# Expert-tile pipeline of the joint phase: row prefetch and transpose moved ahead into the previous tile, PSUM bank reassigned, piece schedule shortened

A Trainium2 kernel in raw Bass, reviewed for correctness before it was run.

## The reference

~~~python
import numpy as np
import jax
import jax.numpy as jnp
def _softmax(x, axis=-1):
    return jax.nn.softmax(x, axis=axis)
def _gelu(x):
    return jax.nn.gelu(x, approximate=True)
def _silu(x):
    return jax.nn.silu(x)
def _sigmoid(x):
    return jax.nn.sigmoid(x)
def _layernorm(x, axis=-1, eps=1e-05):
    m = jnp.mean(x, axis=axis, keepdims=True)
    v = jnp.var(x, axis=axis, keepdims=True)
    return (x - m) / jnp.sqrt(v + eps)
def _scatter_add(tgt, idx, src, axis=0):
    return tgt.at[idx].add(src)
def _segment_sum(src, seg, n):
    return jax.ops.segment_sum(src, seg, n)
kernel_name = 'mk_recurrent_d1_jaxref_r4_bf5041'
def setup_inputs(seed: int=0):
    np.random.seed(seed)
    _w = jnp.asarray
    def _L0_attn_setup():
        import jax, jax.numpy as jnp
        import numpy as np
        D_MODEL = 256
        H = 4
        DK = 128
        DV = 64
        EPS = 1e-05
        SCALE = DK ** (-0.5)
        def _delta_rule(q, k, v, beta):
            b = q.shape[0]
            qt = jnp.moveaxis(q, 1, 0)
            kt = jnp.moveaxis(k, 1, 0)
            vt = jnp.moveaxis(v, 1, 0)
            bt = jnp.moveaxis(beta, 1, 0)
            S0 = jnp.zeros((b, H, DK, DV), q.dtype)
            def step(S, inp):
                q_t, k_t, v_t, b_t = inp
                pred = jnp.einsum('bhk,bhkv->bhv', k_t, S)
                delta = (v_t - pred) * b_t[..., None]
                S = S + k_t[..., :, None] * delta[..., None, :]
                o_t = jnp.einsum('bhk,bhkv->bhv', q_t, S)
                return (S, o_t)
            _, o = jax.lax.scan(step, S0, (qt, kt, vt, bt))
            return jnp.moveaxis(o, 0, 1)
        key = jax.random.key(seed)
        ks = jax.random.split(key, 8)
        w = lambda k, i, o: jax.random.normal(k, (i, o), jnp.float32) * 2.0 ** (-2.5) * (6.0 / (i + o)) ** 0.5 * 2
        return {'x': jax.random.normal(ks[0], (2, 1024, D_MODEL), jnp.float32), 'Wq': w(ks[1], D_MODEL, H * DK), 'Wk': w(ks[2], D_MODEL, H * DK), 'Wv': w(ks[3], D_MODEL, H * DV), 'Wb': w(ks[4], D_MODEL, H), 'Wg': w(ks[5], D_MODEL, H * DV), 'Wo': w(ks[6], H * DV, D_MODEL), 'norm_w': jnp.ones((DV,), jnp.float32)}
    _L0_attn_in = _L0_attn_setup()
    def _L0_ffn_setup():
        import jax, jax.numpy as jnp
        import numpy as np
        B, T, D, E = (4, 256, 256, 8)
        HD = 4 * D
        key = jax.random.key(seed)
        k1, k2, k3, k4 = jax.random.split(key, 4)
        std = 0.5 * D ** (-0.5)
        bound = 3.0 ** 0.5 * std
        x = jax.random.normal(k1, (B, T, D), dtype=jnp.float32)
        router_w = jax.random.normal(k2, (E, D), dtype=jnp.float32) * 0.02
        expert_fc = jax.random.uniform(k3, (E, D, HD), dtype=jnp.float32, minval=-bound, maxval=bound)
        expert_proj = jax.random.normal(k4, (E, D, HD), dtype=jnp.float32) * 0.02
        return {'x': x, 'router_w': router_w, 'expert_fc': expert_fc, 'expert_proj': expert_proj}
    _L0_ffn_in = _L0_ffn_setup()
    _d = {'L0_attn_x': _L0_attn_in['x'], 'L0_attn_Wq': _L0_attn_in['Wq'], 'L0_attn_Wk': _L0_attn_in['Wk'], 'L0_attn_Wv': _L0_attn_in['Wv'], 'L0_attn_Wb': _L0_attn_in['Wb'], 'L0_attn_Wg': _L0_attn_in['Wg'], 'L0_attn_Wo': _L0_attn_in['Wo'], 'L0_attn_norm_w': _L0_attn_in['norm_w'], 'L0_ffn_router_w': _L0_ffn_in['router_w'], 'L0_ffn_expert_fc': _L0_ffn_in['expert_fc'], 'L0_ffn_expert_proj': _L0_ffn_in['expert_proj']}
    _x0 = _d['L0_attn_x']
    _d['L0_attn_x'] = jax.random.normal(jax.random.fold_in(jax.random.key(seed), 1), (2, 2048, 256), dtype=_x0.dtype)
    del _x0
    return _d
def reference(L0_attn_x, L0_attn_Wq, L0_attn_Wk, L0_attn_Wv, L0_attn_Wb, L0_attn_Wg, L0_attn_Wo, L0_attn_norm_w, L0_ffn_router_w, L0_ffn_expert_fc, L0_ffn_expert_proj):
    def _L0_attn_ref(x, Wq, Wk, Wv, Wb, Wg, Wo, norm_w):
        import jax, jax.numpy as jnp
        import numpy as np
        D_MODEL = 256
        H = 4
        DK = 128
        DV = 64
        EPS = 1e-05
        SCALE = DK ** (-0.5)
        def _delta_rule(q, k, v, beta):
            b = q.shape[0]
            qt = jnp.moveaxis(q, 1, 0)
            kt = jnp.moveaxis(k, 1, 0)
            vt = jnp.moveaxis(v, 1, 0)
            bt = jnp.moveaxis(beta, 1, 0)
            S0 = jnp.zeros((b, H, DK, DV), q.dtype)
            def step(S, inp):
                q_t, k_t, v_t, b_t = inp
                pred = jnp.einsum('bhk,bhkv->bhv', k_t, S)
                delta = (v_t - pred) * b_t[..., None]
                S = S + k_t[..., :, None] * delta[..., None, :]
                o_t = jnp.einsum('bhk,bhkv->bhv', q_t, S)
                return (S, o_t)
            _, o = jax.lax.scan(step, S0, (qt, kt, vt, bt))
            return jnp.moveaxis(o, 0, 1)
        b, n, _ = x.shape
        q = (x @ Wq).reshape(b, n, H, DK)
        k = (x @ Wk).reshape(b, n, H, DK)
        v = (x @ Wv).reshape(b, n, H, DV)
        beta = jax.nn.sigmoid(x @ Wb)
        k = k * jax.lax.rsqrt(jnp.sum(k * k, axis=-1, keepdims=True) + 1e-12)
        q = q * SCALE
        o = _delta_rule(q, k, v, beta)
        g = (x @ Wg).reshape(b, n, H, DV)
        o = o * jax.lax.rsqrt(jnp.mean(o * o, axis=-1, keepdims=True) + EPS) * norm_w
        o = o * (g * jax.nn.sigmoid(g))
        return o.reshape(b, n, H * DV) @ Wo
    def _L0_ffn_ref(x, router_w, expert_fc, expert_proj):
        import jax, jax.numpy as jnp
        import numpy as np
        B, T, D, E = (4, 256, 256, 8)
        HD = 4 * D
        logits = jnp.einsum('btd,ed->bte', x, router_w)
        probs = jax.nn.softmax(logits, axis=-1)
        expert_ids = jnp.argmax(probs, axis=-1)
        mask = jax.nn.one_hot(expert_ids, E, dtype=x.dtype)
        h = jnp.einsum('btd,edh->ebth', x, expert_fc)
        h = jnp.square(jax.nn.relu(h))
        out_e = jnp.einsum('ebth,edh->ebtd', h, expert_proj)
        output = jnp.einsum('ebtd,bte->btd', out_e, mask)
        return output
    x = L0_attn_x
    xn = _layernorm(x, axis=-1)
    s = _L0_attn_ref(xn, L0_attn_Wq, L0_attn_Wk, L0_attn_Wv, L0_attn_Wb, L0_attn_Wg, L0_attn_Wo, L0_attn_norm_w)
    g = _silu(_L0_ffn_ref(xn, L0_ffn_router_w, L0_ffn_expert_fc, L0_ffn_expert_proj))
    x = x + s * g
    return x
_drawn_inputs = setup_inputs
def setup_inputs(seed=0):
    import zlib
    import numpy as np
    out = dict(_drawn_inputs(seed))
    spreads = {'L0_attn_norm_w': (1.0, 0.6)}
    factors = {'L0_attn_Wq': 2.696,
     'L0_attn_Wk': 2.7,
     'L0_attn_Wv': 2.707,
     'L0_attn_Wb': 8.0,
     'L0_attn_Wg': 2.802,
     'L0_attn_Wo': 2.697,
     'L0_ffn_router_w': 2.906,
     'L0_ffn_expert_fc': 2.989,
     'L0_ffn_expert_proj': 2.72}
    for name, (base, spread) in spreads.items():
        noise = np.random.default_rng([zlib.crc32(name.encode()), seed]).standard_normal(out[name].shape)
        drawn = base * np.exp(spread * noise) if base else spread * noise
        out[name] = jnp.asarray(drawn.astype(out[name].dtype))
    for name, factor in factors.items():
        out[name] = (out[name] * factor).astype(out[name].dtype)
    return out
~~~

## The kernel before

This version passed the check below.

Parts that the change does not touch are left out, as marked.

~~~python
from contextlib import ExitStack
import concourse.bass as bass
from concourse import mybir
from concourse.alu_op_type import AluOpType as ALU
ACT = mybir.ActivationFunctionType
AX_X = mybir.AxisListType.X
F32 = mybir.dt.float32
F16 = mybir.dt.float16
I32 = mybir.dt.int32
U32 = mybir.dt.uint32
P = 128
B, N, D = 2, 2048, 256
H, DK, DV = 4, 128, 64
E, HD = 8, 1024
KC = D // P
NCH = N // P
NQ = B * NCH
NS = B * H
HC = HD // P
NT = NQ + E - 1
NTP = NT + 1
LEVELS = [2, 4, 8, 16, 32, 64]
SCALE = DK ** -0.5
LN_EPS, RMS_EPS, K_EPS = 1e-5, 1e-5, 1e-12
class Signal:
    def __init__(self, sem, ahead=0):
        self.sem, self.ahead = sem, ahead
class Step:
    def __init__(self, eng, number):
        self.eng = eng
        self.plus1 = eng.snap(number + 1)
        self.plus2 = eng.snap(number + 2)
    def this(self, *signals):
        for s in signals:
            self.eng.wait_ge(s.sem, self.plus2 if s.ahead else self.plus1)
    def last(self, *signals):
        for s in signals:
            assert s.ahead
            self.eng.wait_ge(s.sem, self.plus1)
class Levels:
    def __init__(self, eng, number, n=len(LEVELS)):
        self.eng = eng
        self.values = [eng.snap(number * n + l + 1) for l in range(n)]
    def at(self, l, *sems):
        for s in sems:
            self.eng.wait_ge(s, self.values[l])
def build_program(nc, x, wq, wk, wvg, wbr, wo, norm_w, fc, pj, out):
    with ExitStack() as ctx:
        def sb(name, shape, dt=F32):
            return ctx.enter_context(nc.sbuf_tensor(name, shape, dt))
        def sem(name):
            return ctx.enter_context(nc.semaphore(name))
        def signal(name, ahead=0):
            return Signal(sem(name), ahead)
        def scratch(name, shape, dt=F32):
            return nc.dram_tensor(name, shape, dt, kind="Internal").ap()
        xnT_d = scratch("xnT_d", [NQ + B, P, KC * P])
        sorted_x_d = scratch("sorted_x_d", [NTP * P, D])
        sorted_y_d = scratch("sorted_y_d", [NT * P, D])
        s_d = scratch("s_d", [NQ, P, D])
        fc_sb = sb("fc_sb", [P, E, KC, HD])
        pj_sb = sb("pj_sb", [P, E, HC, D])
        x_all = pj_sb[:, E // 2:, :, :].rearrange("p e c d -> p (e c) d")
        wq_sb = sb("wq_sb", [P, KC, H * DK])
# ... lines 65 to 68 left out
        nw_sb = sb("nw_sb", [P, 1])
        ident = sb("ident", [P, P])
        ident16 = sb("ident16", [P, P], F16)
        pair_neg = sb("pair_neg", [P, P // 2])
# ... lines 73 to 82 left out
        pos = sb("pos", [P, NQ], I32)
        tile_e = sb("tile_e", [1, NT], I32)
        psum = [ctx.enter_context(nc.psum_tensor(f"bank{i}", [P, 512], F32)) for i in range(8)]
        work = ExitStack()
        with work:
            def tmp(name, shape, dt=F32):
                return work.enter_context(nc.sbuf_tensor(name, shape, dt))
# ... lines 90 to 106 left out
            ends = tmp("ends", [P, E + 1])
            tile_row = tmp("tile_row", [1, NT])
            tile_ef = tmp("tile_ef", [1, NT])
            posf = tmp("posf", [P, NQ])
            up_half = tmp("up_half", [P, NQ * H])
            x_in = [sem(f"x_in{k}") for k in range(NCH // 4)]
            w_in, experts_in = sem("w_in"), sem("experts_in")
            scattered = sem("scattered")
            consts = sem("consts")
# ... lines 116 to 133 left out
            with nc.Block() as block:
                @block.sync
                def _(sp):
# ... lines 137 to 146 left out
                    sp.wait_ge(zeroed, 1)
                    with sp.Fori(0, NTP // 4) as j:
                        sp.dma_start(
                            sorted_x_d.rearrange("(j p r) d -> j p (r d)", p=P, r=4)[bass.ds(j, 1)].rearrange("a p n -> (a p) n"),
# ... lines 151 to 153 left out
                    with sp.Fori(0, NCH) as i:
                        st = Step(sp, i)
                        for b in range(B):
                            st.this(xnT_sb[b])
# ... lines 158 to 162 left out
                def _(pool):
# ... lines 164 to 175 left out
                    c(pool.memset(o_eps[:], RMS_EPS / SCALE ** 2))
                    c(pool.memset(ident[:], 0.0))
                    select(ident[:], 0, 1, [[-1, P]], ALU.not_equal, 1.0)
                    c(pool.tensor_copy(ident16[:], ident[:]))
                    c(pool.memset(pair_neg[:], 0.0))
                    select(pair_neg[:], 0, 1, [[-2, P // 2]], ALU.not_equal, -1.0)
# ... lines 182 to 188 left out
                    for k, s in enumerate(LEVELS):
                        m = lvl_mask[:, k, :].rearrange("p (n c) -> p n c", c=s)
                        select(m, -s, 1, [[-2 * s, P // 2 // s], [0, s]], ALU.is_ge)
                        select(m, 2 * s - 1, -1, [[2 * s, P // 2 // s], [0, s]], ALU.is_ge)
                    c(pool.iota(tile_row[:], [[P, NT]], base=0, channel_multiplier=0,
                                allow_small_or_imprecise_dtypes=True))
                    c(pool.iota(prefer[:], [[-1, E]], base=E, channel_multiplier=0,
# ... lines 196 to 293 left out
                def _(act):
# ... lines 295 to 299 left out
                    with act.Fori(0, NCH) as i:
                        st = Step(act, i)
                        out16 = act.snap(16 * i + 16)
                        for b in range(B):
                            st.this(xnT_ps[b])
                            act.wait_ge(xnT_out[b], out16)
                            st.last(lg_ps[b])
                            act.copy(xnT_t[b][:].rearrange("p k n -> p (k n)"), psum[b][:, 0:KC * P]).then_inc(xnT_sb[b].sem, 1)
                    for b in range(B):
                        act.wait_ge(lg_sb[b].sem, NCH + 1)
# ... lines 310 to 315 left out
                def _(pe):
# ... lines 317 to 320 left out
                    def transpose_tiles(i):
                        st = Step(pe, i)
                        for b in range(B):
                            st.this(xn_done[b])
                            st.last(xnT_sb[b])
                            for k in range(KC):
                                ins = pe.transpose(psum[b][:, k * P:(k + 1) * P], xn_t[b][:, k, :], ident[:])
                            ins.then_inc(xnT_ps[b].sem, 1)
                    def tile_logits(i):
                        st = Step(pe, i)
                        for b in range(B):
                            st.this(xnT_sb[b])
                            st.last(lg_sb[b])
                            for k in range(KC):
                                ins = pe.matmul(psum[2 + b][:, 0:H + E], xnT_t[b][:, k, :], wbr_sb[:, k, :],
# ... lines 336 to 347 left out
        with work:
            def tmp(name, shape, dt=F32):
                return work.enter_context(nc.sbuf_tensor(name, shape, dt))
# ... lines 351 to 355 left out
            XT = [tmp(f"XT_{z}", [P, NS, P], F16) for z in "hl"]
            PT = [tmp(f"PT_{z}", [P, NS, P], F16) for z in "hl"]
            Pm = tmp("Pm", [P, NS, P // 2], F16)
            M = tmp("M", [P, NS, P], F16)
            Z = tmp("Z", [P, NS, P], F16)
# ... lines 361 to 377 left out
            s_sb = og[:].rearrange("p (b h) n -> p b (h n)", b=B)
            xs = tmp("xs", [P, D])
            xsT = tmp("xsT", [P, KC, P])
            r_sb = tmp("r_sb", [P, HD])
            hT = tmp("hT", [P, HC, P])
            y_sb = tmp("y_sb", [P, D])
            def g(name):
# ... lines 385 to 403 left out
            og1, og_ok = g("og1"), g("og_ok")
            ogTp, ogT_ok, sp_, s_ok = g("ogTp"), g("ogT_ok"), g("sp_"), g("s_ok")
            s_out, s_zero = sem("s_out"), sem("s_zero")
            rows_in, y_out = sem("rows_in"), sem("y_out")
            xsTp, xsT_ok, yp, y_ok = g("xsTp"), g("xsT_ok"), g("yp"), g("y_ok")
            hp, relu_ok, rTp, sq_ok = (gb(n) for n in ("hp", "relu_ok", "rTp", "sq_ok"))
            def h4(t, b):
                return t[:, H * b:H * (b + 1), :]
            def bank4(k):
                return psum[k][:].rearrange("p (h n) -> p h n", h=H)
            def half4(k):
                return psum[k][:, 0:H * DV].rearrange("p (h n) -> p h n", h=H)
            def bank8(k):
                return psum[k][:].rearrange("p (h n) -> p h n", h=NS)
            def evens(t, s, odd=0):
                return t.rearrange("p h (n two c) -> p h n two c", two=2, c=s)[:, :, :, odd, :]
            Q_BANK, O_BANK, S_BANK = 2, 3, 4
            VG_BANK = PT_BANK = [4, 2]
            XS_BANK = Y_BANK = 5
            H_BANK = [6, 7]
            TILES_PER_STEP = 3
            PIECES = 1 + 1 + 2 * KC + 2 + HC + 1
            FIRST_JOINT = NCH - NT // TILES_PER_STEP
            def steps(eng, step, before_tiles=None):
                step(0, True, False, False)
                with eng.Fori(1, FIRST_JOINT) as i:
                    step(i, True, True, False)
                if before_tiles:
                    before_tiles()
                with eng.Fori(FIRST_JOINT, NCH) as i:
                    step(i, True, True, True)
                step(NCH, False, True, False)
            def first_tile(i):
                return TILES_PER_STEP * (i - FIRST_JOINT)
            with nc.Block() as block:
                @block.sync
                def _(sp):
                    sp.sem_inc(s_out, 16 * B)
                    sp.sem_inc(y_out, 16)
                    def load_chunk(i):
                        for b in range(B):
                            sp.dma_start(xt[b][:].rearrange("p k n -> p (k n)"),
                                         xnT_d[bass.ds(2 * i + b, 1)].rearrange("a p n -> p (a n)")).then_inc(xt_in[b], 16)
                    def load_rows(j):
                        sp.dma_start(xs[:], sorted_x_d.rearrange("(j p) d -> j p d", p=P)[bass.ds(j, 1)]
                                     .rearrange("a p n -> p (a n)")).then_inc(rows_in, 16)
                    def store_s(i):
                        Step(sp, i).this(s_ok)
                        for b in range(B):
                            sp.dma_start(s_d[bass.ds(2 * i + b, 1)].rearrange("a p n -> p (a n)"),
                                         s_sb[:, b, :]).then_inc(s_out, 16)
                    load_chunk(0)
                    Step(sp, 0).this(*VGp)
                    load_chunk(1)
                    for i in range(1, FIRST_JOINT):
                        Step(sp, i).this(*VGp)
                        load_chunk(i + 1)
                        store_s(i - 1)
                        if i == 1:
                            sp.wait_ge(scattered, 16 * NQ)
                            load_rows(0)
                            for e in range(E // 2, E):
                                sp.dma_start(pj_sb[:, e], pj[e].rearrange("(c p) n -> p c n", p=P)).then_inc(experts_in, 16)
                    with sp.Fori(FIRST_JOINT, NCH) as i:
                        Step(sp, i).this(*VGp)
                        load_chunk(i + 1)
                        store_s(i - 1)
                        for r in range(TILES_PER_STEP):
                            j = first_tile(i) + r
                            st = Step(sp, j)
                            st.this(xsTp)
                            load_rows(j + 1)
                            st.this(y_ok)
                            sp.dma_start(sorted_y_d.rearrange("(j p) d -> j p d", p=P)[bass.ds(j, 1)]
                                         .rearrange("a p n -> p (a n)"), y_sb[:]).then_inc(y_out, 16)
                    store_s(NCH - 1)
                    sp.wait_ge(s_out, 16 * B * (NCH + 1))
                    sp.wait_ge(y_out, 16 * (NT + 1))
                    for b in range(B):
                        sp.wait_ge(xt_in[b], 16 * (NCH + 1))
                    sp.wait_ge(rows_in, 16 * (NT + 1))
                @block.tensor
                def _(pe):
                    for s in (*VGp, *Kp, *Qp, *kTp, *Gp, *PTp, *M0p, *Fp, *Zp, KSp, Up, Op, dSp, ogTp, sp_,
                              xsTp, *hp, *rTp, yp):
                        pe.sem_inc(s.sem, 1)
                    def pairs(outp, lhs, rhs, start=True, stop=True):
                        pe.matmul(outp, lhs[0], rhs[0], start=start, stop=False)
                        pe.matmul(outp, lhs[0], rhs[1], start=False, stop=False)
                        return pe.matmul(outp, lhs[1], rhs[0], start=False, stop=stop)
                    def expert_tile(j):
                        st = Step(pe, j)
                        ex = pe.value_load(tile_e[0:1, bass.ds(j, 1)], min_val=0, max_val=E - 1)
                        pe.wait_ge(rows_in, pe.snap(16 * j + 16))
                        st.last(y_ok)
                        for k in range(KC):
                            ins = pe.transpose(psum[XS_BANK][:, k * P:(k + 1) * P], xs[:, k * P:(k + 1) * P], ident[:])
                        ins.then_inc(xsTp.sem, 1)
                        yield
                        yield
                        for n in range(2):
                            for k in range(KC):
                                if k == 0:
                                    st.this(xsT_ok)
                                    st.last(sq_ok[n])
                                ins = pe.matmul(psum[H_BANK[n]][:], xsT[:, k, :],
                                                fc_sb[:, bass.ds(ex, 1), k, n * 512:(n + 1) * 512].rearrange("p a n -> p (a n)"),
                                                start=(k == 0), stop=(k == KC - 1))
                                if k == KC - 1:
                                    ins.then_inc(hp[n].sem, 1)
                                yield
                        for n in range(2):
                            st.this(relu_ok[n])
                            for c in range(4):
                                ins = pe.transpose(psum[H_BANK[n]][:, c * P:(c + 1) * P],
                                                   r_sb[:, n * 512 + c * P:n * 512 + (c + 1) * P], ident[:])
                            ins.then_inc(rTp[n].sem, 1)
                            yield
                        for c in range(HC):
                            if c % 4 == 0:
                                st.this(sq_ok[c // 4])
                            ins = pe.matmul(psum[Y_BANK][:, 0:D], hT[:, c, :],
                                            pj_sb[:, bass.ds(ex, 1), c, :].rearrange("p a n -> p (a n)"),
                                            start=(c == 0), stop=(c == HC - 1))
                            if c == HC - 1:
                                ins.then_inc(yp.sem, 1)
                            yield
                        yield
                    def step(i, ahead, chain, tiles):
                        if ahead:
                            st, lv = Step(pe, i), Levels(pe, i)
                            in16 = pe.snap(16 * i + 16)
                        if chain:
                            sc = Step(pe, i - 1)
                        def pieces():
                            for r in range(TILES_PER_STEP):
                                yield from expert_tile(pe.snap(first_tile(i) + r))
                        rest = pieces() if tiles else iter(())
                        def experts(n):
                            for _ in range(n):
                                next(rest, None)
                        if chain:
                            sc.last(Sh_ok, Sl_ok)
                            sc.this(P32[0])
                            for h in range(NS):
                                kT = [kT16[:, h // H, z, h % H, :] for z in range(2)]
                                ins = pairs(bank8(S_BANK)[:, h, :], kT, [S16[z][:, h, :] for z in range(2)])
                            ins.then_inc(KSp.sem, 1)
                        if ahead:
                            for b in range(B):
                                pe.wait_ge(xt_in[b], in16)
                                st.last(dZf_ok[b])
                                for k in range(KC):
                                    ins = pe.matmul(psum[b][:], xt[b][:, k, :], wk_sb[:, k, :],
# ... lines 558 to 565 left out
                        def q_rows(b):
                            if b == 0:
                                st.last(P32[1])
                            else:
                                st.this(qh_ok[0], ql_ok[0])
# ... lines 571 to 575 left out
                        def vg_rows(b):
                            if b == 0:
                                st.last(P32[0], S32s)
                            else:
                                st.this(qh_ok[1], ql_ok[1])
# ... lines 581 to 587 left out
                        if chain:
                            sc.this(*Ph_ok, *Pl_ok, Uh_ok, Ul_ok)
                            sc.last(s_ok)
                            for h in range(NS):
                                U = [U16[z][:, h, :] for z in range(2)]
# ... lines 593 to 620 left out
                        if chain:
                            sc.this(og_ok)
                            for b in range(B):
                                for k in range(KC):
                                    ins = pe.transpose(psum[O_BANK][:, (b * KC + k) * P:(b * KC + k + 1) * P],
                                                       og[:, H * b + 2 * k:H * b + 2 * k + 2, :].rearrange("p h n -> p (h n)"),
                                                       ident[:])
                            ins.then_inc(ogTp.sem, 1)
                        if ahead:
# ... lines 630 to 677 left out
                                ins.then_inc(dZp[b], 1)
                            experts(2)
                        for b in range(B):
                            st.this(Xl_ok[b])
                            lv.at(len(LEVELS) - 1, dZ_ok[b])
                            for h in range(H):
                                o = bank4(b)[:, h, :]
                                pe.matmul(o, XT[1][:, H * b + h, :], M[:, H * b + h, :], start=True, stop=False)
                                ins = pe.matmul(o, XT[0][:, H * b + h, :], M[:, H * b + h, :], start=False, stop=True)
                            ins.then_inc(Fp[b].sem, 1)
                        experts(2)
                        for b in range(B):
                            st.this(F_ok[b])
                            for h in range(H):
                                ins = pe.matmul(bank4(b)[:, h, :], Fr[:, H * b + h, :], Z[:, H * b + h, :],
                                                start=True, stop=True)
                            ins.then_inc(Zp[b].sem, 1)
                        experts(PIECES * TILES_PER_STEP)
                    steps(pe, step, lambda: pe.wait_ge(experts_in, 16 * 2 * E))
                @block.scalar
                def _(act):
                    for s in (*ksq, *kT_ok, *qh_ok, *sig_ok, *M0_ok, *dZf_ok, osq, ogT_ok, s_ok,
                              xsT_ok, *relu_ok, *sq_ok, y_ok):
                        act.sem_inc(s.sem, 1)
                    for e in range(E):
                        act.dma_start(fc_sb[:, e], fc[e].rearrange("(k p) n -> p k n", p=P)).then_inc(experts_in, 16)
                    act.wait_ge(zero_rows, 16 * (NTP // 4 + 1))
                    for e in range(E // 2):
                        act.dma_start(pj_sb[:, e], pj[e].rearrange("(c p) n -> p c n", p=P)).then_inc(experts_in, 16)
                    def expert_tile(j):
                        st = Step(act, j)
                        st.this(xsTp)
                        st.last(*hp)
                        act.copy(xsT[:].rearrange("p k n -> p (k n)"), psum[XS_BANK][:, 0:KC * P]).then_inc(xsT_ok.sem, 1)
                        yield
                        yield
                        for n in range(2):
                            yield
                            st.this(hp[n])
                            st.last(rTp[n])
                            act.activation(r_sb[:, n * 512:(n + 1) * 512], psum[H_BANK[n]][:], ACT.Relu).then_inc(relu_ok[n].sem, 1)
                            yield
                        for n in range(2):
                            st.this(rTp[n])
                            st.last(yp)
                            act.activation(hT[:, 4 * n:4 * n + 4, :].rearrange("p c n -> p (c n)"), psum[H_BANK[n]][:],
                                           ACT.Square).then_inc(sq_ok[n].sem, 1)
                            yield
                        for _ in range(HC - 1):
                            yield
                        st.this(yp)
                        act.wait_ge(y_out, act.snap(16 * j + 16))
                        act.copy(y_sb[:], psum[Y_BANK][:, 0:D]).then_inc(y_ok.sem, 1)
                        yield
                        yield
                    def step(i, ahead, chain, tiles):
                        if ahead:
                            st, lv = Step(act, i), Levels(act, i)
                        if chain:
                            sc = Step(act, i - 1)
                        def pieces():
                            for r in range(TILES_PER_STEP):
                                yield from expert_tile(act.snap(first_tile(i) + r))
                        rest = pieces() if tiles else iter(())
                        def experts(n):
                            for _ in range(n):
                                next(rest, None)
                        if ahead:
                            for b in range(B):
                                st.this(Kp[b])
                                st.last(F_ok[b])
                                act.activation(h4(f32_t, b), bank4(b), ACT.Square).then_inc(ksq[b].sem, 1)
                        def q_hi(b):
                            st.this(Qp[b])
                            st.last(Op)
                            act.copy(h4(qT16[0], b), bank4(Q_BANK)).then_inc(qh_ok[b].sem, 1)
                        experts(1)
                        if ahead:
                            q_hi(0)
                        if chain:
                            sc.this(Op)
                            sc.last(oss_ok)
                            act.activation(osq_sb[:], bank8(O_BANK), ACT.Square, scale=DV ** -0.5).then_inc(osq.sem, 1)
                        experts(4)
                        if ahead:
                            for b in range(B):
                                st.this(kTp[b])
                                st.last(KSp)
                                act.copy(kT16[:, b].rearrange("p z h n -> p (z h n)"), psum[b][:].bitcast(F16)).then_inc(kT_ok[b].sem, 1)
                            q_hi(1)
                            experts(2)
                            for b in range(B):
                                st.this(VGp[b])
                                st.last(og1)
                                act.activation(h4(gate, b).rearrange("p h n -> p (h n)"), psum[VG_BANK[b]][:, H * DV:],
                                               ACT.Sigmoid).then_inc(sig_ok[b].sem, 1)
                        experts(2)
                        if chain:
                            sc.this(ogTp)
                            act.copy(ogT[:].rearrange("p b k n -> p (b k n)"), psum[O_BANK][:]).then_inc(ogT_ok.sem, 1)
                            sc.this(sp_)
                            act.copy(s_sb.rearrange("p b n -> p (b n)"), psum[O_BANK][:]).then_inc(s_ok.sem, 1)
                        if not ahead:
                            return
                        for b in range(B):
                            st.this(M0p[b])
                            act.copy(evens(h4(M, b), 1), half4(b).unsqueeze(3)).then_inc(M0_ok[b].sem, 1)
                        for l, s in enumerate(LEVELS):
                            experts(3)
                            for b in range(B):
                                lv.at(l, dZp[b])
                                act.copy(evens(h4(Z, b), s, 1), half4(b).rearrange("p h (n c) -> p h n c", c=s)).then_inc(dZ_ok[b], 1)
                            experts(2)
                        experts(2)
                        for b in range(B):
                            st.this(Zp[b])
                            act.copy(h4(Zf[1], b), bank4(b)).then_inc(dZf_ok[b].sem, 1)
                        experts(PIECES * TILES_PER_STEP)
                    steps(act, step)
                @block.vector
                def _(dve):
                    for s in (*kssum, *kn, *kh_ok, *ql_ok, *gate_ok, *Xh_ok, *P32, *Ph_ok,
                              *Z0_ok, *F_ok, R32, Rh_ok, Rl_ok, Uh_ok, Ul_ok, S32s, Sh_ok,
                              Sl_ok, oss_ok, og1):
                        dve.sem_inc(s.sem, 1)
                    dve.memset(S32[:], 0.0).then_inc(s_zero, 1)
                    for z in range(2):
                        dve.memset(S16[z][:], 0.0).then_inc(s_zero, 1)
                    dve.wait_ge(s_zero, 3)
                    def step(i, ahead, chain, tiles):
                        if ahead:
                            st, lv = Step(dve, i), Levels(dve, i)
                            kr, xp = Levels(dve, i, 3), Levels(dve, i, 2)
                            rt = root[:, bass.ds(2 * i, 2), :].rearrange("p b h -> p (b h)")
                        if chain:
                            sc = Step(dve, i - 1)
                            sc.this(KSp, *gate_ok)
                            sc.last(dSp)
                            dve.tensor_tensor(ru32[:], v_sb[:], bank8(S_BANK), ALU.subtract).then_inc(R32.sem, 1)
                            sc.this(R32)
# ... lines 818 to 829 left out
                        if ahead:
                            kr.at(2, krn_ok)
                            for b in range(B):
# ... lines 833 to 836 left out
                                st.this(kn[b])
                                st.last(dSp)
                                dve.tensor_copy(h4(k16[0], b), h4(f32_t, b)).then_inc(kh_ok[b].sem, 1)
                        def q_lo(b):
# ... lines 841 to 844 left out
                        if chain:
                            sc.this(dSp)
                            sc.last(S32s, Sl_ok)
                            dve.tensor_tensor(S32[:], bank8(S_BANK), S32[:], ALU.add).then_inc(S32s.sem, 1)
                            sc.this(S32s)
                            dve.tensor_copy(S16[0][:], S32[:]).then_inc(Sh_ok.sem, 1)
                            sc.this(Op, *gate_ok)
                            sc.this(osq)
                            dve.wait_ge(s_out, 16 * B * i if isinstance(i, int) else dve.snap(16 * B * i))
                            dve.tensor_tensor(og[:], bank8(O_BANK), gate[:], ALU.mult).then_inc(og1.sem, 1)
                            dve.tensor_reduce(oss[:], osq_sb[:], AX_X, ALU.add).then_inc(oss_ok.sem, 1)
# ... lines 856 to 859 left out
                        for b in range(B):
                            st.last(Up)
                            dve.tensor_copy(h4(M, b), ident16[:].unsqueeze(1).to_broadcast([P, H, P]))
                            dve.tensor_copy(h4(Z, b), ident16[:].unsqueeze(1).to_broadcast([P, H, P]))
                        q_lo(1)
                        for b in range(B):
# ... lines 866 to 870 left out
                            xp.at(0, X32[b])
                            st.last(Up)
                            dve.tensor_copy(h4(XT[0], b), h4(f32_t, b)).then_inc(Xh_ok[b].sem, 1)
                            xp.at(1, X32[b])
                            zo = evens(h4(Z, b), 1, 1).rearrange("p h n c -> p h (n c)")
                            dve.tensor_tensor(zo, zo, h4(Pm, b), ALU.add).then_inc(Z0_ok[b].sem, 1)
                        for b in range(B):
                            st.this(sig_ok[b])
                            st.last(R32)
                            dve.tensor_tensor(h4(v_sb, b), psum[VG_BANK[b]][:, 0:H * DV].rearrange("p (h n) -> p h n", h=H),
                                              rt[:, H * b:H * (b + 1)].unsqueeze(2).to_broadcast([P, H, DV]),
# ... lines 882 to 884 left out
                        def masked_p(b):
# ... lines 886 to 888 left out
                            st.this(P32[b])
                            st.last(Op)
                            dve.tensor_copy(h4(PT[0], b), h4(f32_t, b)).then_inc(Ph_ok[b].sem, 1)
                        for l, s in enumerate(LEVELS):
# ... lines 893 to 907 left out
                        for b in range(B):
                            st.this(Fp[b], ImM_ok[b])
                            dve.tensor_tensor(h4(Fr, b), bank4(b), h4(ImM, b), ALU.add).then_inc(F_ok[b].sem, 1)
                    steps(dve, step)
                @block.gpsimd
                def _(pool):
                    for s in (*kl_ok, *Xl_ok, *Pl_ok, *ImM_ok, og_ok):
                        pool.sem_inc(s.sem, 1)
                    def scatter(q0, q1):
                        for q in range(q0, q1):
                            pool.indirect_dma_start(
                                out=sorted_x_d, out_offset=bass.IndirectOffsetOnAxis(ap=pos[:, q:q + 1].bitcast(U32), axis=0),
                                in_=x_all[:, q, :], in_offset=None).then_inc(scattered, 16)
                    def step(i, ahead, chain, tiles):
                        if ahead:
                            st, lv, kr = Step(pool, i), Levels(pool, i), Levels(pool, i, 3)
                            st.this(*kssum)
                            pool.tensor_tensor(krn[:], kss[:], k_eps[:], ALU.add).then_inc(krn_ok, 1)
# ... lines 926 to 933 left out
                        if chain:
                            sc, orv = Step(pool, i - 1), Levels(pool, i - 1, 2)
                            sc.this(oss_ok)
                            pool.tensor_tensor(orn[:], oss[:], o_eps[:], ALU.add).then_inc(orn_ok, 1)
# ... lines 938 to 942 left out
                        if ahead:
                            for b in range(B):
                                st.this(Xh_ok[b])
                                st.last(Zp[b])
                                pool.tensor_tensor(h4(XT[1], b), h4(f32_t, b), h4(XT[0], b), ALU.subtract).then_inc(Xl_ok[b].sem, 1)
                            for b in range(B):
                                st.this(Ph_ok[b])
                                st.last(Op)
                                pool.tensor_tensor(h4(PT[1], b), h4(f32_t, b), h4(PT[0], b), ALU.subtract).then_inc(Pl_ok[b].sem, 1)
                            for b in range(B):
                                st.this(Pl_ok[b])
                                lv.at(len(LEVELS) - 1, dM_ok[b])
                                pool.tensor_tensor(h4(ImM, b), ident16[:].unsqueeze(1).to_broadcast([P, H, P]), h4(M, b),
                                                   ALU.subtract).then_inc(ImM_ok[b].sem, 1)
                    pool.wait_ge(zero_rows, 16 * (NTP // 4 + 1))
                    step(0, True, False, False)
                    scatter(0, NQ // 2)
                    step(1, True, True, False)
                    scatter(NQ // 2, NQ)
                    for i in range(2, FIRST_JOINT):
                        step(i, True, True, False)
                    with pool.Fori(FIRST_JOINT, NCH) as i:
                        step(i, True, True, True)
                    step(NCH, False, True, False)
        GROUPS = 4
        CG = NCH // GROUPS
# ... lines 969 to 982 left out
        with nc.Block() as block:
            @block.sync
            def _(sp):
# ... lines 986 to 992 left out
                with sp.Fori(0, NCH) as i:
                    sp.wait_ge(f3, sp.snap(i + 1))
                    sp.dma_start(o_v[bass.ds(i, 1)].rearrange("a p b d -> p (a b) d"),
                                 gf[:, bass.ds(2 * i, 2), :]).then_inc(o_out, 16)
# ... lines 997 to 1022 left out
def kernel(L0_attn_x, L0_attn_Wq, L0_attn_Wk, L0_attn_Wv, L0_attn_Wb, L0_attn_Wg, L0_attn_Wo,
# ... lines 1024 to 1028 left out
    arrays = {
# ... lines 1030 to 1035 left out
        "norm_w": np.tile(as_np(L0_attn_norm_w), P // DV).reshape(P, 1),
# ... lines 1037 to 1041 left out
    args = [nc.dram_tensor(n, a.shape, mybir.dt.from_np(a.dtype), kind="ExternalInput").ap()
            for n, a in arrays.items()]
    out = nc.dram_tensor("out_x", [B, N, D], F32, kind="ExternalOutput").ap()
# ... lines 1045 to 1048 left out
~~~

## The change

The change takes the row transpose and its copy to `xsT` off the front of each expert tile. While tile j is still in its second matmul, TensorE transposes the rows of tile j+1 into the first hidden-layer bank, and ScalarE copies them out. The row load runs one tile further ahead, so the scratch is padded to 44 tiles. A tile then takes 15 pieces instead of 17 in the interleaved schedule, and the output bank no longer doubles as the transpose bank.

~~~diff
--- before.py
+++ after.py
@@ -17,9 +17,9 @@
 NQ = B * NCH
 NS = B * H
 HC = HD // P
 NT = NQ + E - 1
-NTP = NT + 1
+NTP = NT + 5
 LEVELS = [2, 4, 8, 16, 32, 64]
 SCALE = DK ** -0.5
 LN_EPS, RMS_EPS, K_EPS = 1e-5, 1e-5, 1e-12
 class Signal:
@@ -418,12 +418,13 @@
             def evens(t, s, odd=0):
                 return t.rearrange("p h (n two c) -> p h n two c", two=2, c=s)[:, :, :, odd, :]
             Q_BANK, O_BANK, S_BANK = 2, 3, 4
             VG_BANK = PT_BANK = [4, 2]
-            XS_BANK = Y_BANK = 5
+            Y_BANK = 5
             H_BANK = [6, 7]
+            XS_BANK = H_BANK[0]
             TILES_PER_STEP = 3
-            PIECES = 1 + 1 + 2 * KC + 2 + HC + 1
+            PIECES = 2 * KC + 2 + HC + 1
             FIRST_JOINT = NCH - NT // TILES_PER_STEP
             def steps(eng, step, before_tiles=None):
                 step(0, True, False, False)
                 with eng.Fori(1, FIRST_JOINT) as i:
@@ -463,26 +464,28 @@
                             sp.wait_ge(scattered, 16 * NQ)
                             load_rows(0)
                             for e in range(E // 2, E):
                                 sp.dma_start(pj_sb[:, e], pj[e].rearrange("(c p) n -> p c n", p=P)).then_inc(experts_in, 16)
+                    Step(sp, 0).this(xsTp)
+                    load_rows(1)
                     with sp.Fori(FIRST_JOINT, NCH) as i:
                         Step(sp, i).this(*VGp)
                         load_chunk(i + 1)
                         store_s(i - 1)
                         for r in range(TILES_PER_STEP):
                             j = first_tile(i) + r
                             st = Step(sp, j)
-                            st.this(xsTp)
-                            load_rows(j + 1)
+                            Step(sp, j + 1).this(xsTp)
+                            load_rows(j + 2)
                             st.this(y_ok)
                             sp.dma_start(sorted_y_d.rearrange("(j p) d -> j p d", p=P)[bass.ds(j, 1)]
                                          .rearrange("a p n -> p (a n)"), y_sb[:]).then_inc(y_out, 16)
                     store_s(NCH - 1)
                     sp.wait_ge(s_out, 16 * B * (NCH + 1))
                     sp.wait_ge(y_out, 16 * (NT + 1))
                     for b in range(B):
                         sp.wait_ge(xt_in[b], 16 * (NCH + 1))
-                    sp.wait_ge(rows_in, 16 * (NT + 1))
+                    sp.wait_ge(rows_in, 16 * (NT + 2))
                 @block.tensor
                 def _(pe):
                     for s in (*VGp, *Kp, *Qp, *kTp, *Gp, *PTp, *M0p, *Fp, *Zp, KSp, Up, Op, dSp, ogTp, sp_,
                               xsTp, *hp, *rTp, yp):
@@ -490,23 +493,21 @@
                     def pairs(outp, lhs, rhs, start=True, stop=True):
                         pe.matmul(outp, lhs[0], rhs[0], start=start, stop=False)
                         pe.matmul(outp, lhs[0], rhs[1], start=False, stop=False)
                         return pe.matmul(outp, lhs[1], rhs[0], start=False, stop=stop)
+                    def transpose_rows(j):
+                        pe.wait_ge(rows_in, pe.snap(16 * j + 16))
+                        Step(pe, j).last(*sq_ok)
+                        for k in range(KC):
+                            ins = pe.transpose(psum[XS_BANK][:, k * P:(k + 1) * P], xs[:, k * P:(k + 1) * P], ident[:])
+                        ins.then_inc(xsTp.sem, 1)
                     def expert_tile(j):
                         st = Step(pe, j)
                         ex = pe.value_load(tile_e[0:1, bass.ds(j, 1)], min_val=0, max_val=E - 1)
-                        pe.wait_ge(rows_in, pe.snap(16 * j + 16))
-                        st.last(y_ok)
-                        for k in range(KC):
-                            ins = pe.transpose(psum[XS_BANK][:, k * P:(k + 1) * P], xs[:, k * P:(k + 1) * P], ident[:])
-                        ins.then_inc(xsTp.sem, 1)
-                        yield
-                        yield
                         for n in range(2):
                             for k in range(KC):
-                                if k == 0:
+                                if k == 0 and n == 0:
                                     st.this(xsT_ok)
-                                    st.last(sq_ok[n])
                                 ins = pe.matmul(psum[H_BANK[n]][:], xsT[:, k, :],
                                                 fc_sb[:, bass.ds(ex, 1), k, n * 512:(n + 1) * 512].rearrange("p a n -> p (a n)"),
                                                 start=(k == 0), stop=(k == KC - 1))
                                 if k == KC - 1:
@@ -519,17 +520,21 @@
                                                    r_sb[:, n * 512 + c * P:n * 512 + (c + 1) * P], ident[:])
                             ins.then_inc(rTp[n].sem, 1)
                             yield
                         for c in range(HC):
+                            if c == 0:
+                                st.last(y_ok)
                             if c % 4 == 0:
                                 st.this(sq_ok[c // 4])
+                            if c == 6:
+                                transpose_rows(j + 1)
+                                yield
                             ins = pe.matmul(psum[Y_BANK][:, 0:D], hT[:, c, :],
                                             pj_sb[:, bass.ds(ex, 1), c, :].rearrange("p a n -> p (a n)"),
                                             start=(c == 0), stop=(c == HC - 1))
                             if c == HC - 1:
                                 ins.then_inc(yp.sem, 1)
                             yield
-                        yield
                     def step(i, ahead, chain, tiles):
                         if ahead:
                             st, lv = Step(pe, i), Levels(pe, i)
                             in16 = pe.snap(16 * i + 16)
@@ -692,9 +697,12 @@
                                 ins = pe.matmul(bank4(b)[:, h, :], Fr[:, H * b + h, :], Z[:, H * b + h, :],
                                                 start=True, stop=True)
                             ins.then_inc(Zp[b].sem, 1)
                         experts(PIECES * TILES_PER_STEP)
-                    steps(pe, step, lambda: pe.wait_ge(experts_in, 16 * 2 * E))
+                    def first_rows():
+                        pe.wait_ge(experts_in, 16 * 2 * E)
+                        transpose_rows(0)
+                    steps(pe, step, first_rows)
                 @block.scalar
                 def _(act):
                     for s in (*ksq, *kT_ok, *qh_ok, *sig_ok, *M0_ok, *dZf_ok, osq, ogT_ok, s_ok,
                               xsT_ok, *relu_ok, *sq_ok, y_ok):
@@ -703,15 +711,13 @@
                         act.dma_start(fc_sb[:, e], fc[e].rearrange("(k p) n -> p k n", p=P)).then_inc(experts_in, 16)
                     act.wait_ge(zero_rows, 16 * (NTP // 4 + 1))
                     for e in range(E // 2):
                         act.dma_start(pj_sb[:, e], pj[e].rearrange("(c p) n -> p c n", p=P)).then_inc(experts_in, 16)
+                    def keep_rows(j):
+                        Step(act, j).this(xsTp)
+                        act.copy(xsT[:].rearrange("p k n -> p (k n)"), psum[XS_BANK][:, 0:KC * P]).then_inc(xsT_ok.sem, 1)
                     def expert_tile(j):
                         st = Step(act, j)
-                        st.this(xsTp)
-                        st.last(*hp)
-                        act.copy(xsT[:].rearrange("p k n -> p (k n)"), psum[XS_BANK][:, 0:KC * P]).then_inc(xsT_ok.sem, 1)
-                        yield
-                        yield
                         for n in range(2):
                             yield
                             st.this(hp[n])
                             st.last(rTp[n])
@@ -722,14 +728,16 @@
                             st.last(yp)
                             act.activation(hT[:, 4 * n:4 * n + 4, :].rearrange("p c n -> p (c n)"), psum[H_BANK[n]][:],
                                            ACT.Square).then_inc(sq_ok[n].sem, 1)
                             yield
-                        for _ in range(HC - 1):
+                        for _ in range(6):
                             yield
+                        keep_rows(j + 1)
+                        yield
+                        yield
                         st.this(yp)
                         act.wait_ge(y_out, act.snap(16 * j + 16))
                         act.copy(y_sb[:], psum[Y_BANK][:, 0:D]).then_inc(y_ok.sem, 1)
-                        yield
                         yield
                     def step(i, ahead, chain, tiles):
                         if ahead:
                             st, lv = Step(act, i), Levels(act, i)
@@ -792,9 +800,9 @@
                         for b in range(B):
                             st.this(Zp[b])
                             act.copy(h4(Zf[1], b), bank4(b)).then_inc(dZf_ok[b].sem, 1)
                         experts(PIECES * TILES_PER_STEP)
-                    steps(act, step)
+                    steps(act, step, lambda: keep_rows(0))
                 @block.vector
                 def _(dve):
                     for s in (*kssum, *kn, *kh_ok, *ql_ok, *gate_ok, *Xh_ok, *P32, *Ph_ok,
                               *Z0_ok, *F_ok, R32, Rh_ok, Rl_ok, Uh_ok, Ul_ok, S32s, Sh_ok,
~~~

## The check

The check is the build for the chip, then a run in the instruction-level simulator with its race detector on. The run must end, and the outputs must be finite and agree with the reference within bounds. The ways it can end:

A. it passes
B. a data race: two accesses to the same memory (SBUF, PSUM or DRAM) that nothing orders, a PSUM bank conflict among them
C. a semaphore race: a wait that different increments can meet, or an increment or clear that is not ordered with a wait and can change what the wait sees
D. deadlock or hang: instructions wait on each other for ever, whether the build finds the cycle, the simulator stops, or the run times out
E. NaN or inf turns up in an output or on the way
F. wrong values: finite, but they differ from the reference by more than the check allows
G. a read of memory that was never written or still holds another tile's data, or an access out of bounds
H. the build refuses the kernel: no space, an operand or instruction that the hardware rules do not allow, or a check of the builder such as low-precision accumulation
I. the chip stops the program with an error

## The review, before the run

`NT` is 39, `NTP` is 44, `FIRST_JOINT` is 3, and tiles run from 0 to 38. Signals with an initial `sem_inc` are taken as `ahead`, so `this` waits for number+2 and `last` for number+1.

**`xs`.** The sync engine writes it and TensorE reads it.
- `Step(sp, 0).this(xsTp)` waits for 2, which is the initial 1 plus transpose 0; then row tile 1 is loaded.
- In the loop, `Step(sp, j + 1).this(xsTp)` waits for j+3, meaning transposes 0 to j+1 are done; then `load_rows(j + 2)` runs.
- Each load follows the transpose that consumed the previous one, so `rows_in` has one DMA in flight at a time.
- There are 1+1+39 = 41 loads, and the final wait is 16·(NT+2) = 16·41. There are 40 transposes, so `xsTp` ends at 41, exactly the last wait.

**`sorted_x_d`.** The highest tile read is 40, below 44. Zeroing covers 44·128 = 5632 = 11·512 rows, and `NTP // 4` is 11 in the loop and in the waits. Tiles 39 and 40 are zeros, not unwritten memory. Loads follow the `scattered` wait, and the scatter follows `zero_rows`.

**Bank 6** (`XS_BANK = H_BANK[0]`).
- The transpose of j+1 waits `Step(pe, j).last(*sq_ok)` with argument j+1, hence j+2. Both Square reads of tile j are done.
- ScalarE reads the bank after `this(xsTp)`.
- The next n=0 matmul waits `st.this(xsT_ok)`, so it cannot overwrite the bank early.

**Bank 7.** The per-n `st.last(sq_ok[n])` is gone. TensorE has already waited for both `sq_ok` signals of the previous tile inside `transpose_rows`.

**Bank 5.** Only the tile output remains there. `st.last(y_ok)` at c == 0 waits for the previous copy. The transpose at c == 6 falls inside this accumulation group but targets another bank, so it does not clear the group's written bits.

**`xsT`.** The old `st.last(*hp)` is gone. ScalarE waits `st.this(hp[n])` for both halves of tile j before it reaches `keep_rows(j + 1)`, so the matmuls reading `xsT` have finished. `r_sb`, `hT` and `y_sb` keep their waits.

**Prologue.**
- TensorE runs `transpose_rows(0)` after step 2 and ScalarE runs `keep_rows(0)` at the same place.
- The sync engine has already issued chunk 3 and `store_s(1)` before it waits for `xsTp`. Step 2 needs only chunk 2 and `store_s(0)`.
- `experts_in` reaches 8+4+4 DMAs = 256.

**Pieces.** TensorE yields 4+2+8+1 = 15 times; ScalarE yields 4+2+6+2+1 = 15. Numbered from 0:
- `hp` is produced at TensorE pieces 1 and 3 and consumed at ScalarE pieces 1 and 3.
- `rTp` is at 4 and 5 on both engines.
- `xsTp` is at 12 on both, and `yp` at 14 on both.
- In the other direction, TensorE piece 5 needs ScalarE piece 3, and piece 6 needs piece 4. The next piece 0 needs piece 12.
- The least distance is two, as in the old schedule. The drain of 45 covers three tiles.

**Least trusted place: these pieces inside the recurrence.** ScalarE now waits for `rTp[0]` in its `experts(4)` block, before `kT_ok`. TensorE piece 4 needs a Relu that ScalarE issues after `osq`, which waits for `Op`. A deadlock needs TensorE to place piece 4 before `Op`, or after its use of `kT_ok`.

The matching TensorE `experts` calls are in omitted lines. The space before the `Op` block fits one `experts(1)` and `q_rows(0)`, matching ScalarE. In the levels, the visible `experts(2)` after `dZp` matches ScalarE's `experts(2)` after its Z copy.

**Sync order.** The row load needed at piece 27 follows `VGp` and `s_ok`, both before the levels. The load needed at piece 12 was issued in the previous step.

**Build.** There is no new SBUF. A few more `snap` values per tile are short-lived. `XS_BANK` is defined after `H_BANK`. The arithmetic is unchanged.

Chances: A 88%, B 2%, C 1%, D 5%, E 0.5%, F 1%, G 0.5%, H 1.5%, I 0.5%.
Forecast: A

## The result

The version passed the check. It also gave the right result on a Trainium2 chip.

## Which parts matter

Each of these was run through the same check:

- the change without its part at lines 21 to 425 (from `NTP = NT + 1`) of the kernel before: was refused by the build ("IndexError: For AP AP { tensor: Py(0x7fbf742fe980), offset: Int(0), ap: BoxedI64Pairs([[32768, 40], [256, 128], [1, 256]]), const_val: None, runtime_checks: RuntimeChecks(None), dep_tracking_offset: None }, index DynSlice(start=RuntimeValue(val=BinaryOp(left=RuntimeValue(val=BinaryOp(left=RuntimeValue(val=BinaryOp(left=RuntimeValue(val=RegisterHandles(handles=(RegisterHandle(name="SP_SP___fori_598_i_snap_601", engine=SP),)), min_val=3, max_val=15, guaranteed_mod_val=0, out_of_modulus=1), right=RuntimeValue(val=-3, min_val=-3, max_val=-3, guaranteed_mod_v")

## Why

**Bounds of the scratch.** This is the one part with a run behind it. `NT` is 39 and `FIRST_JOINT` is 3, so the last trip (i = 15, r = 2) gives j = 38, and `load_rows(j + 2)` reads tile 40. `sorted_x_d` must therefore hold at least 41 tiles.

With lines 21 to 425 restored, `NTP` is 40. The build then refused an access pattern of `[32768, 40]`, with an index whose register has `max_val=15` and is offset by -3.

`NTP = NT + 5` gives 44. The zeroing view is `"(j p r) d -> j p (r d)"` with p=P and r=4, so the tile count should be a multiple of 4, and 44 is the least such value above 40. The loop `sp.Fori(0, NTP // 4)` then covers 11·512 = 5632 rows. Tiles 39 and 40 are thus written before they are read.

**`xs`, one buffer, loaded one tile further ahead.** `Step(sp, j + 1).this(xsTp)` waits for j+3: the initial 1 plus transposes 0 to j+1. Only then does `load_rows(j + 2)` overwrite `xs`. Keeping `st.this(xsTp)` would have waited for transposes 0 to j only, and the load could have overwritten tile j+1 before TensorE read it (not run). The same wait keeps one row load in flight, so each multiple of 16 on `rows_in` stands for one landed load. There are 41 loads against `16 * (NT + 2)`.

**Bank 5, an open accumulation group.** At `c == 6` the transpose is issued between matmuls of the group in `psum[Y_BANK][:, 0:D]`. `XS_BANK = H_BANK[0]` sends it to bank 6. Left in bank 5, it would have written columns 0 to 255, exactly the partial sums of the output (not run; the run with that line restored stopped at the index error).

**Bank 6, the new sharing.** Tile j's Square reads come first. TensorE waits for them at `st.this(sq_ok[c // 4])` for c = 0 and 4, and again at `Step(pe, j).last(*sq_ok)`, called with j+1; both ask for j+2. ScalarE reads the bank after `Step(act, j).this(xsTp)`. The next tile's first matmul waits at `st.this(xsT_ok)`, which follows that read. Writing `this` instead of `last` in `transpose_rows` would have asked for Squares that depend on the transpose itself (not run).

**Bank 7.** The dropped `st.last(sq_ok[n])` for n = 1 is replaced by the `sq_ok[1]` wait at c = 4 of the previous tile.

**`xsT`.** The dropped `st.last(*hp)` is replaced by program order on ScalarE: both `st.this(hp[n])` waits of tile j come before `keep_rows(j + 1)`. The matmuls that read the old `xsT` have finished by then.

**Interleaving.** Both generators yield 15 times per tile. TensorE's transpose and ScalarE's `keep_rows` are both in piece 12 counted from 0, and `yp` and its copy are both in piece 14. `PIECES` is 15, so the final `experts(PIECES * TILES_PER_STEP)` can drain all three tiles.

**Not settled.** Several of TensorE's `experts` calls are in lines left out. That the pieces never wait in a ring follows from the run having ended, not from a count of every call. Restoring the bank or `PIECES` alone was not tried, and no timing is shown.

## On a chip

This version also gave the right result on a Trainium2 chip, so for the inputs run there the question is answered. In general a simulator pass leaves timing open: the Trainium skill's page on PSUM says that two engines on one bank and quadrant raise an error without stalling, and that clearing another group's written bits raises no error at all. Here the semaphore waits quoted above guard the shared use of bank 6, and the choice of another bank than 5, not lucky timing, keeps the transpose out of the open group.

## The review in hindsight

The review was right, and counting decided it. It turned `Step(sp, j + 1).this(xsTp)` into "j+3, meaning transposes 0 to j+1 are done", and it found the highest tile read to be 40, below 44. The refused build confirms that bound: with 40 tiles the same index is out of range.

It also found replacements for removed waits: `sq_ok` inside `transpose_rows` for bank 7, and the `hp` waits on ScalarE for `xsT`. Its check that the transpose at `c == 6` targets another bank than the open group covers the change's most exposed line.

It named the piece interleaving as the place of least trust and kept 5% for a deadlock, because the TensorE calls are omitted. That was a fair reading of what is printed; the run closed it. One small gap: it showed that 44 tiles are zeroed completely but did not say that a bare 41 would not fit the zeroing view in groups of four.

## What to carry to other kernels

When a load is moved one trip further ahead, recompute the highest index it reaches on the last trip and compare it with the scratch; here 40 tiles were refused and 44 passed. Check that the loop which initialises the padding covers the new tiles too. For every wait the change removes, name the wait or the in-order step that now does its work, with its value. A transpose, or a matmul with the first-matmul flag, that is moved inside an open accumulation group needs another PSUM bank, or at least other quadrants, since the skill's PSUM page says a first matmul clears the written bits of its whole bank in the quadrants it writes.
